# Two-slot buffering of the attention probabilities, with the sync engine's waits and the vector engine's slot order reworked

A Trainium2 kernel in raw Bass, reviewed for correctness before it was run.

## The reference

~~~python
import numpy as np
import jax
import jax.numpy as jnp
def _softmax(x, axis=-1):
    return jax.nn.softmax(x, axis=axis)
def _gelu(x):
    return jax.nn.gelu(x, approximate=True)
def _silu(x):
    return jax.nn.silu(x)
def _sigmoid(x):
    return jax.nn.sigmoid(x)
def _layernorm(x, axis=-1, eps=1e-5):
    m = jnp.mean(x, axis=axis, keepdims=True)
    v = jnp.var(x, axis=axis, keepdims=True)
    return (x - m) / jnp.sqrt(v + eps)
def _scatter_add(tgt, idx, src, axis=0):
    return tgt.at[idx].add(src)
def _segment_sum(src, seg, n):
    return jax.ops.segment_sum(src, seg, n)
kernel_name = 'mk_adj_preln_d2_adj_512_28f7ba'
def setup_inputs(seed: int = 0):
    np.random.seed(seed)
    _w = jnp.asarray
    def _rec_inputs():
        import jax
        import jax.numpy as jnp
        _gk = jax.random.key(seed)
        x = -0.001547 + 1.001 * jax.random.normal(jax.random.fold_in(_gk, 1), (128, 128, 512), jnp.float32)
        _w = (1.0 + jnp.arange(128, dtype=jnp.float32)) ** -0.5
        _w = _w / _w.mean()
        _pij = jnp.clip(0.125 * _w[:, None] * _w[None, :], 0.0, 1.0)
        _a = jax.random.uniform(jax.random.fold_in(_gk, 2), (128, 128)) < _pij
        _a = jnp.logical_or(_a, jnp.swapaxes(_a, -1, -2))
        _a = jnp.logical_or(_a, jnp.eye(128, dtype=bool))
        _af = _a.astype(jnp.float32)
        _af = _af * jax.random.uniform(jax.random.fold_in(_gk, 3), (128, 128), jnp.float32, 0.05, 0.237401)
        adj = _af
        return x, adj
    x, adj = _rec_inputs()
    def _L0_gnn_setup():
        import jax, jax.numpy as jnp
        import numpy as np
        key = jax.random.key(seed)
        k1, k2, k3, k4 = jax.random.split(key, 4)
        B, D, N = (4, 128, 512)
        scale = 1.0 / np.sqrt(2 * D)
        x = jax.random.normal(k1, (B, D, N), dtype=jnp.float32)
        W1 = jax.random.normal(k2, (D, D), dtype=jnp.float32) * scale
        W2 = jax.random.normal(k3, (D, D), dtype=jnp.float32) * scale
        b = jax.random.normal(k4, (D,), dtype=jnp.float32) * scale
        return {'x': x, 'W1': W1, 'W2': W2, 'b': b}
    _L0_gnn_all = _L0_gnn_setup()
    _L0_gnn_in = {k: v for k, v in _L0_gnn_all.items() if k in ('b', )}
    del _L0_gnn_all
    def _L1_gnn_setup():
        import jax, jax.numpy as jnp
        import numpy as np
        B, N, D = (4, 2048, 512)
        H, HD = (8, 64)
        key = jax.random.key(seed)
        ks = jax.random.split(key, 6)
        x = jax.random.normal(ks[0], (B, N, D), dtype=jnp.float32)
        adj = (jax.random.uniform(ks[1], (N, N)) < 0.1).astype(jnp.float32)
        adj = jnp.maximum(adj, jnp.eye(N, dtype=jnp.float32))
        s = 0.02
        Wq = jax.random.normal(ks[2], (D, H * HD), dtype=jnp.float32) * s
        Wk = jax.random.normal(ks[3], (D, H * HD), dtype=jnp.float32) * s
        Wv = jax.random.normal(ks[4], (D, H * HD), dtype=jnp.float32) * s
        bq = jnp.zeros((H * HD,), dtype=jnp.float32)
        bk = jnp.zeros((H * HD,), dtype=jnp.float32)
        bv = jnp.zeros((H * HD,), dtype=jnp.float32)
        return {'x': x, 'adj': adj, 'Wq': Wq, 'bq': bq, 'Wk': Wk, 'bk': bk, 'Wv': Wv, 'bv': bv}
    _L1_gnn_all = _L1_gnn_setup()
    _L1_gnn_in = {k: v for k, v in _L1_gnn_all.items() if k in ('Wq', 'bq', 'Wk', 'bk', 'Wv', 'bv', )}
    del _L1_gnn_all
    return {
        "x": x,
        "adj": adj,
        "L0_gnn_b": _L0_gnn_in["b"],
        "L1_gnn_Wq": _L1_gnn_in["Wq"],
        "L1_gnn_bq": _L1_gnn_in["bq"],
        "L1_gnn_Wk": _L1_gnn_in["Wk"],
        "L1_gnn_bk": _L1_gnn_in["bk"],
        "L1_gnn_Wv": _L1_gnn_in["Wv"],
        "L1_gnn_bv": _L1_gnn_in["bv"],
    }
def reference(x, adj, L0_gnn_b, L1_gnn_Wq, L1_gnn_bq, L1_gnn_Wk, L1_gnn_bk, L1_gnn_Wv, L1_gnn_bv):
    import jax
    import jax.numpy as jnp
    def _L0_gnn_ref(x, W1, W2, b):
        import jax, jax.numpy as jnp
        import numpy as np
        A = jnp.einsum('od,bdn->bon', W1, x)
        C = jnp.einsum('od,bdn->bon', W2, x) + b[None, :, None]
        pre = A[:, :, None, :] + (C - A)[:, :, :, None]
        out = jnp.max(jax.nn.relu(pre), axis=-1)
        return out
    def _L1_gnn_ref(x, adj, Wq, bq, Wk, bk, Wv, bv):
        import jax, jax.numpy as jnp
        import numpy as np
        B, N, D = (4, 2048, 512)
        H, HD = (8, 64)
        b, n, _ = x.shape
        q = (x @ Wq + bq).reshape(b, n, H, HD)
        k = (x @ Wk + bk).reshape(b, n, H, HD)
        v = (x @ Wv + bv).reshape(b, n, H, HD)
        scores = jnp.einsum('bihd,bjhd->bhij', q, k) / jnp.sqrt(jnp.float32(HD))
        mask = jnp.where(adj == 0, jnp.float32(-1000000000.0), jnp.float32(0.0))
        scores = scores + mask[None, None, :, :]
        weights = jax.nn.softmax(scores, axis=-1)
        out = jnp.einsum('bhij,bjhd->bihd', weights, v)
        return out.reshape(b, n, H * HD)
    h = jnp.maximum(_layernorm(x, axis=-1), 0.0)
    x = x + _L0_gnn_ref(h, adj, adj, L0_gnn_b)
    h = jnp.maximum(_layernorm(x, axis=-1), 0.0)
    x = x + _L1_gnn_ref(h, adj, L1_gnn_Wq, L1_gnn_bq, L1_gnn_Wk, L1_gnn_bk, L1_gnn_Wv, L1_gnn_bv)
    return x
_drawn_inputs = setup_inputs
def setup_inputs(seed=0):
    import zlib
    import numpy as np
    out = dict(_drawn_inputs(seed))
    spreads = {'L1_gnn_bq': (0.0, 0.8), 'L1_gnn_bk': (0.0, 0.8), 'L1_gnn_bv': (0.0, 0.302)}
    factors = {'L0_gnn_b': 3.242, 'L1_gnn_Wq': 8.0, 'L1_gnn_Wk': 8.0}
    for name, (base, spread) in spreads.items():
        noise = np.random.default_rng([zlib.crc32(name.encode()), seed]).standard_normal(out[name].shape)
        drawn = base * np.exp(spread * noise) if base else spread * noise
        out[name] = jnp.asarray(drawn.astype(out[name].dtype))
    for name, factor in factors.items():
        out[name] = (out[name] * factor).astype(out[name].dtype)
    return out
~~~

## The kernel before

This version passed the check below.

~~~python
from contextlib import ExitStack
import numpy as np
import concourse.bass as bass
from concourse import mybir
ALU = mybir.AluOpType
ACT = mybir.ActivationFunctionType
F32 = mybir.dt.float32
F16 = mybir.dt.float16
U32 = mybir.dt.uint32
AX = mybir.AxisListType
P = 128
H, HD = 8, 64
GROUP = 4
RING = 8
H_SCALE = 2.0 ** 11
W_SCALE = 2.0 ** 14
P_SCALE = 2.0 ** -21
BIAS_SHARE = 2.0 ** -8
EXP_BITS = 0x7F800000
LOAD_AHEAD, MOMENTS_AHEAD, NORM_AHEAD, TURN_AHEAD, PREP_AHEAD, X1_AHEAD = 8, 6, 5, 5, 4, 1
ATTN_BEHIND, OUT_BEHIND, STORE_BEHIND = 5, 6, 7
def graph_layers(nc, x, adj, b0, wq, bq, wk, bk, wv, bv, out):
    B, N, D = x.shape
    assert N == P and D == H * HD and B % (2 * GROUP) == 0
    KC = D // P
    VW = HD + 1
    VP = HD + 2
    with ExitStack() as ctx:
        def sb(name, shape, dt=F32):
            return ctx.enter_context(nc.sbuf_tensor(name, shape, dt))
        def ps(name, shape, dt=F32):
            return ctx.enter_context(nc.psum_tensor(name, shape, dt))
        def sem(name):
            return ctx.enter_context(nc.semaphore(name))
        ident = sb("ident", [P, P])
        ones = sb("ones", [P, P])
        adj_sb = sb("adj_sb", [P, P])
        mask8 = sb("mask8", [P, P])
        adjT = sb("adjT", [P, 2, P], F16)
        w_raw = sb("w_raw", [P, 3, KC, D])
        w16 = sb("w16", [P, 3, 2, KC, D], F16)
        bqk = sb("bqk", [P, 2, KC])
        b0_col = sb("b0_col", [P, 1])
        bv_rows = sb("bv_rows", [P, D])
        peak = sb("peak", [P, 4])
        peak_all = sb("peak_all", [P, 4])
        peak_min = sb("peak_min", [P, 4])
        pow2 = sb("pow2", [P, 4])
        pow2_inv = sb("pow2_inv", [P, 4])
        pow2_inv15 = sb("pow2_inv15", [P, 4])
        pow2_invx = sb("pow2_invx", [P, 4])
        up = sb("up", [P, 4])
        down = sb("down", [P, 4])
        undo = sb("undo", [P, 3])
        redo = sb("redo", [P, 2])
        score_scale = sb("score_scale", [P, 1])
        bqk_peak = sb("bqk_peak", [P, 2])
        w_peak = sb("w_peak", [P, 2])
        bqk_up = sb("bqk_up", [P, 2, KC])
        minus_half = sb("minus_half", [P, 1])
        eps = sb("eps", [P, 1])
        plus_minus = sb("plus_minus", [P, 2])
        x_in = sb("x_in", [P, RING, D])
        xbv = sb("xbv", [P, D])
        x1 = sb("x1", [P, RING, D])
        y = sb("y", [P, 2, D])
        stats = sb("stats", [P, 2, 6])
        mean_var = sb("mean_var", [P, 2, 2])
        var_eps = sb("var_eps", [P, 2, 1])
        inv_std = sb("inv_std", [P, 2, 1])
        h_mul = sb("h_mul", [P, 2, 2])
        h_add = sb("h_add", [P, 2, 1])
        h32 = sb("h32", [P, 2, D])
        h16 = sb("h16", [P, 4, 2, D], F16)
        hT = sb("hT", [P, 2, 2, KC, GROUP, P], F16)
        a_max = sb("a_max", [P, RING, 1])
        c_col = sb("c_col", [P, RING, 1])
        qk32 = sb("qk32", [P, 2, GROUP * P])
        qkT = sb("qkT", [P, 2, 2, 2, KC, GROUP, P], F16)
        v16 = sb("v16", [P, 2, 2, GROUP, H, VP], F16)
        masked = sb("masked", [P, H, P])
        row_max = sb("row_max", [P, H])
        shifted = sb("shifted", [P, H, P])
        probs = sb("probs", [P, H, P])
        probs16 = sb("probs16", [P, 2, H, P], F16)
        probsT = sb("probsT", [P, 2, H, P], F16)
        inv_sum = sb("inv_sum", [P, 2, H // 2])
        out_scale = sb("out_scale", [P, 2, H // 2])
        attn = sb("attn", [P, 2, D])
        proj = ps("proj", [P, 4, 512])
        A_BANK, V_BANK = 2, 3
        sc = ps("sc", [P, 2, 512])
        o_ps = ps("o_ps", [P, 2, 512])
        o_view = o_ps[:, :, 0:H // 2 * VW].rearrange("p t (h e) -> p t h e", e=VW)
        x_loaded = [sem(f"x_loaded{i}") for i in range(RING)]
        y_stored = [sem(f"y_stored{i}") for i in range(2)]
        adj_loaded, bias_loaded = sem("adj_loaded"), sem("bias_loaded")
        w_loaded = [sem(f"w_loaded{j}") for j in range(3)]
        ident_step, pool_const = sem("ident_step"), sem("pool_const")
        peak_done, peak_all_done, scale_step, scale_done = sem("peak_done"), sem("peak_all_done"), sem("scale_step"), sem("scale_done")
        w_peak_done, down_done, undo_done, redo_done, bias_done, score_scale_done = (
            sem("w_peak_done"), sem("down_done"), sem("undo_done"), sem("redo_done"), sem("bias_done"), sem("score_scale_done"))
        mask_done, adjT_ready, heads_done, rests_done = sem("mask_done"), sem("adjT_ready"), sem("heads_done"), sem("rests_done")
        bn_done, mv_done, norm_step, norm_done = sem("bn_done"), sem("mv_done"), sem("norm_step"), sem("norm_done")
        h32_done, h_head_done, h_rest_done = sem("h32_done"), sem("h_head_done"), sem("h_rest_done")
        hT_done = [sem(f"hT_done{i}") for i in range(GROUP)]
        a_ready, a_evac = sem("a_ready"), sem("a_evac")
        qk_ready, qk_evac, qk_head_done, qk_rest_done = sem("qk_ready"), sem("qk_evac"), sem("qk_head_done"), sem("qk_rest_done")
        v_ready, v_head_done, v_evac = sem("v_ready"), sem("v_head_done"), sem("v_evac")
        s_ready, masked_done, max_done, shifted_done, probs_done = (
            sem("s_ready"), sem("masked_done"), sem("max_done"), sem("shifted_done"), sem("probs_done"))
        probs_head_done, probs_rest_done, probsT_done = sem("probs_head_done"), sem("probs_rest_done"), sem("probsT_done")
        o_ready, inv_sum_done, out_scale_done, o_evac = sem("o_ready"), sem("inv_sum_done"), sem("out_scale_done"), sem("o_evac")
        c_done, xc_done, x1_done, y_done = sem("c_done"), sem("xc_done"), sem("x1_done"), sem("y_done")
        def wait(eng, s, count):
            if not isinstance(count, int) or count > 0:
                eng.wait_ge(s, count)
        def in_range(base, k):
            return not isinstance(base, int) or 0 <= base + k < B
        def qk_place(k, u, part):
            return qkT[:, k // GROUP % 2, part, u // KC, u % KC, :, :].rearrange("p g n -> p (g n)")
        MATRICES = (3, 0, 2, 1)
        TAIL = [(B, k) for k in range(-ATTN_BEHIND, 0)]
        pairs_of_banks = (sc, proj[:, 0:2, :])
        def wait_transposed(eng, base, k):
            eng.wait_ge(hT_done[k % GROUP], 4 * (base + k - k % GROUP) + 16)
        def slots(eng, slot, after_first=None):
            for k in range(RING):
                slot(0, k)
                if k == 0 and after_first:
                    after_first()
            with eng.Fori(RING, B - 2 * RING + 1, RING) as base:
                for k in range(RING):
                    slot(base, k)
            for k in range(RING):
                slot(B - RING, k)
        block = ctx.enter_context(nc.Block())
        @block.sync
        def _(sp):
            def load(base, k):
                if in_range(base, k):
                    wait(sp, x1_done, base + k - RING + 1)
                    sp.dma_start(x_in[:, k % RING, :], x[base + k, :, :]).then_inc(x_loaded[k % RING], 16)
            def store(base, k):
                if in_range(base, k):
                    sp.wait_ge(y_done, base + k + 1)
                    sp.dma_start(out[base + k, :, :], y[:, k % 2, :]).then_inc(y_stored[k % 2], 16)
            load(0, 0)
            sp.dma_start(adj_sb[:, :], adj).then_inc(adj_loaded, 16)
            for k in range(1, PREP_AHEAD):
                load(0, k)
            for j, w in ((0, wq), (2, wv), (1, wk)):
                sp.dma_start(w_raw[:, j, :, :], w.rearrange("(c p) n -> p c n", p=P)).then_inc(w_loaded[j], 16)
            for k in range(PREP_AHEAD, LOAD_AHEAD):
                load(0, k)
            def transpose(base, k):
                if in_range(base, k):
                    sp.dma_start_transpose(
                        hT[:, k // GROUP % 2, :, :, k % GROUP, :].rearrange("p s c n -> p (s c) n"),
                        h16[:, k % 4, :, :].rearrange("p s n -> p (s n)")).then_inc(hT_done[k % GROUP], 16)
            def transpose_probs(base, k):
                if in_range(base, k):
                    sp.dma_start_transpose(probsT[:, :, :, :].rearrange("p s h n -> p (s h) n"),
                                           probs16[:, :, :, :].rearrange("p s h n -> p (s h n)")).then_inc(probsT_done, 16)
            def slot(base, k):
                if isinstance(base, int):
                    load(base, k + LOAD_AHEAD)
                else:
                    sp.wait_ge(o_evac, base + k - OUT_BEHIND + 1)
                    sp.dma_start(x_in[:, k % RING, :], x[base + k + LOAD_AHEAD, :, :]).then_inc(x_loaded[k % RING], 16)
                if isinstance(base, int) and in_range(base, k - ATTN_BEHIND):
                    sp.wait_ge(probs_rest_done, base + k - ATTN_BEHIND + 1)
                    wait(sp, o_ready, base + k - ATTN_BEHIND)
                transpose_probs(base, k - ATTN_BEHIND)
                if isinstance(base, int) and in_range(base, k + TURN_AHEAD):
                    m = base + k + TURN_AHEAD
                    sp.wait_ge(h_rest_done, m + 1)
                    wait(sp, qk_ready, 2 * (m - m % GROUP - GROUP))
                    wait(sp, v_ready, m + 1 - 2 * GROUP)
                transpose(base, k + TURN_AHEAD)
                store(base, k - STORE_BEHIND)
            for k in range(TURN_AHEAD):
                sp.wait_ge(h_rest_done, k + 1)
                transpose(0, k)
            slots(sp, slot)
            for k in range(-ATTN_BEHIND, 0):
                sp.wait_ge(probs_rest_done, B + k + 1)
                sp.wait_ge(o_ready, B + k)
                transpose_probs(B, k)
                store(B, k - 2)
            store(B, -2)
            store(B, -1)
            for k in range(2):
                sp.wait_ge(y_stored[k], 16 * (B // 2))
        @block.gpsimd
        def _(pool):
            pool.memset(ident[:, :], 0.0).then_inc(ident_step, 1)
            pool.memset(minus_half[:, :], -0.5).then_inc(pool_const, 1)
            pool.memset(eps[:, :], 1e-5).then_inc(pool_const, 1)
            pool.memset(plus_minus[:, 0:1], H_SCALE).then_inc(pool_const, 1)
            pool.memset(plus_minus[:, 1:2], -H_SCALE).then_inc(pool_const, 1)
            pool.wait_ge(ident_step, 1)
            pool.affine_select(out=ident[:, :], in_=ident[:, :], compare_op=ALU.not_equal, fill=1.0, base=0,
                               pattern=[[-1, P]], channel_multiplier=1).then_inc(ident_step, 1)
            pool.wait_ge(pool_const, 4)
            def norm_scales(base, k):
                if in_range(base, k):
                    r = k % 2
                    m = base + k
                    pool.wait_ge(mv_done, m + 1)
                    pool.tensor_tensor(var_eps[:, r, :], mean_var[:, r, 1:2], eps[:, :], ALU.add).then_inc(norm_step, 1)
                    pool.wait_ge(norm_step, 3 * m + 1)
                    pool.tensor_tensor(inv_std[:, r, :], var_eps[:, r, :], minus_half[:, :],
                                       ALU.pow).then_inc(norm_step, 1)
                    pool.wait_ge(norm_step, 3 * m + 2)
                    wait(pool, h_head_done, m - 1)
                    wait(pool, h32_done, m - 1)
                    pool.tensor_tensor(h_mul[:, r, :], inv_std[:, r, :].to_broadcast([P, 2]), plus_minus[:, :],
                                       ALU.mult).then_inc(norm_step, 1)
                    pool.wait_ge(norm_step, 3 * m + 3)
                    pool.tensor_tensor(h_add[:, r, :], mean_var[:, r, 0:1], h_mul[:, r, 1:2],
                                       ALU.mult).then_inc(norm_done, 1)
            def rest(base, k):
                if in_range(base, k):
                    pool.wait_ge(h32_done, base + k + 1)
                    pool.wait_ge(h_head_done, base + k + 1)
                    if in_range(base, k - 4):
                        pool.wait_ge(a_ready, base + k - 3)
                        wait_transposed(pool, base, k - 4)
                    pool.tensor_tensor(h16[:, k % 4, 1, :], h32[:, k % 2, :], h16[:, k % 4, 0, :],
                                       ALU.subtract).then_inc(h_rest_done, 1)
            def finish(base, k):
                if in_range(base, k):
                    m = base + k
                    pool.wait_ge(o_evac, m + 1)
                    pool.wait_ge(x1_done, m + 1)
                    wait(pool, y_stored[k % 2], (m - k % 2) * 8)
                    pool.tensor_tensor(y[:, k % 2, :], attn[:, k % 2, :], x1[:, k % RING, :],
                                       ALU.add).then_inc(y_done, 1)
            def add_c(base, k):
                if in_range(base, k):
                    m = base + k
                    wait(pool, y_done, m - RING + 1)
                    wait(pool, x1_done, m)
                    pool.tensor_tensor(xbv[:, :], x_in[:, k % RING, :], bv_rows[:, :], ALU.add).then_inc(xc_done, 1)
                    pool.wait_ge(xc_done, m + 1)
                    pool.wait_ge(c_done, m + 1)
                    pool.tensor_tensor(x1[:, k % RING, :], xbv[:, :],
                                       c_col[:, k % RING, :].to_broadcast([P, D]), ALU.add).then_inc(x1_done, 1)
            def qk_rest(base, k, u):
                if in_range(base, k):
                    count = 2 * (base + k) + u % 2 + 1
                    pool.wait_ge(qk_evac, count)
                    pool.wait_ge(qk_head_done, count)
                    pool.tensor_tensor(qk_place(k, u, 1), qk32[:, u % 2, :], qk_place(k, u, 0),
                                       ALU.subtract).then_inc(qk_rest_done, 1)
            def peak_over_rows(i):
                c = MATRICES[i]
                pool.wait_ge(peak_done, i + 1)
                pool.partition_all_reduce(peak_all[:, c:c + 1], peak[:, c:c + 1], P,
                                          bass.bass_isa.ReduceOp.max).then_inc(peak_all_done, 1)
            norm_scales(0, 0)
            peak_over_rows(0)
            norm_scales(0, 1)
            rest(0, 0)
            norm_scales(0, 2)
            rest(0, 1)
            norm_scales(0, 3)
            rest(0, 2)
            peak_over_rows(1)
            rest(0, 3)
            peak_over_rows(2)
            norm_scales(0, 4)
            rest(0, 4)
            norm_scales(0, 5)
            peak_over_rows(3)
            pool.wait_ge(bias_loaded, 64)
            for k in range(X1_AHEAD):
                add_c(0, k)
            assert (NORM_AHEAD, MOMENTS_AHEAD) == (5, 6)
            def slot(base, k):
                u = 2 * (k % GROUP)
                add_c(base, k + X1_AHEAD)
                rest(base, k + NORM_AHEAD)
                qk_rest(base, k, u)
                norm_scales(base, k + MOMENTS_AHEAD)
                qk_rest(base, k, u + 1)
                finish(base, k - OUT_BEHIND)
            slots(pool, slot)
            for k in range(-OUT_BEHIND, 0):
                finish(B, k)
        @block.scalar
        def _(act):
            def normalise(base, k):
                if in_range(base, k):
                    m = base + k
                    act.wait_ge(norm_done, m + 1)
                    wait(act, h_rest_done, m - 1)
                    if in_range(base, k - 4):
                        act.wait_ge(a_ready, m - 3)
                        wait_transposed(act, base, k - 4)
                    args = dict(scale=h_mul[:, k % 2, 0:1], bias=h_add[:, k % 2, :])
                    nc.scalar.activation(h32[:, k % 2, :], x_in[:, k % RING, :], ACT.Relu, **args).then_inc(h32_done, 1)
                    nc.scalar.activation(h16[:, k % 4, 0, :], x_in[:, k % RING, :], ACT.Relu, **args).then_inc(h_head_done, 1)
            def qk_out(base, k, u):
                if in_range(base, k):
                    count = 2 * (base + k) + u % 2 + 1
                    if isinstance(base, int) and base == 0 and k % GROUP % 2 == 0 and k < GROUP:
                        act.wait_ge(bias_done, u // KC + 1)
                    act.wait_ge(qk_ready, count)
                    place = proj[:, u % 2, :]
                    bias = bqk_up[:, u // KC, u % KC:u % KC + 1]
                    nc.scalar.activation(qk_place(k, u, 0), place, ACT.Identity, scale=P_SCALE, bias=bias).then_inc(qk_head_done, 1)
                    wait(act, qk_rest_done, count - 2)
                    nc.scalar.activation(qk32[:, u % 2, :], place, ACT.Identity, scale=P_SCALE, bias=bias).then_inc(qk_evac, 1)
            def v_head(base, k):
                if in_range(base, k):
                    act.wait_ge(v_ready, base + k + 1)
                    nc.scalar.activation(v16[:, 0, k // GROUP % 2, k % GROUP, :, 0:HD],
                                         proj[:, V_BANK, :].rearrange("p (h d) -> p h d", d=HD),
                                         ACT.Copy, scale=P_SCALE).then_inc(v_head_done, 1)
            def exps(base, k):
                if in_range(base, k):
                    m = base + k
                    act.wait_ge(shifted_done, m + 1)
                    wait(act, probsT_done, m * 16)
                    nc.scalar.activation(probs16[:, 0, :, :], shifted[:, :, :], ACT.Exp, scale=HD ** -0.5).then_inc(probs_head_done, 1)
                    wait(act, probs_rest_done, m)
                    nc.scalar.activation(probs[:, :, :], shifted[:, :, :], ACT.Exp, scale=HD ** -0.5).then_inc(probs_done, 1)
            def c_of(base, k):
                if in_range(base, k):
                    m = base + k
                    if isinstance(base, int) and m == 0:
                        act.wait_ge(down_done, 1)
                    act.wait_ge(a_evac, m + 1)
                    wait(act, x1_done, m - RING + 1)
                    nc.scalar.activation(c_col[:, k % RING, :], a_max[:, k % RING, :], ACT.Relu, scale=down[:, 3:4],
                                         bias=b0_col[:, :]).then_inc(c_done, 1)
            def w_head(j, batch):
                act.wait_ge(scale_done, batch + 1)
                nc.scalar.activation(w16[:, j, 0, :, :], w_raw[:, j, :, :], ACT.Identity, scale=up[:, j:j + 1]).then_inc(heads_done, 1)
            act.dma_start(b0_col[:, :], b0.rearrange("(p a) -> p a", a=1)).then_inc(bias_loaded, 16)
            act.dma_start(bqk[:, 0, :], bq.rearrange("(c p) -> p c", p=P), allow_slow_non_contiguous=True).then_inc(bias_loaded, 16)
            act.dma_start(bqk[:, 1, :], bk.rearrange("(c p) -> p c", p=P), allow_slow_non_contiguous=True).then_inc(bias_loaded, 16)
            act.dma_start(bv_rows[:, :], bv.partition_broadcast(P)).then_inc(bias_loaded, 16)
            normalise(0, 0)
            act.wait_ge(scale_done, 1)
            act.wait_ge(adjT_ready, 1)
            nc.scalar.activation(adjT[:, 0, :], proj[:, A_BANK, 0:P], ACT.Identity, scale=up[:, 3:4]).then_inc(heads_done, 1)
            for k in range(1, PREP_AHEAD):
                normalise(0, k)
            w_head(0, 1)
            normalise(0, 4)
            w_head(2, 2)
            act.wait_ge(bias_loaded, 64)
            for k in range(X1_AHEAD):
                c_of(0, k)
            def slot(base, k):
                u = 2 * (k % GROUP)
                v_head(base, k - 1)
                c_of(base, k + X1_AHEAD)
                normalise(base, k + NORM_AHEAD)
                qk_out(base, k, u)
                exps(base, k - ATTN_BEHIND)
                qk_out(base, k, u + 1)
            slots(act, slot, after_first=lambda: w_head(1, 3))
            v_head(B, -1)
            for graph in TAIL:
                exps(*graph)
        @block.vector
        def _(dve):
            def stats_of(base, k):
                if in_range(base, k):
                    m = base + k
                    dve.wait_ge(x_loaded[k % RING], 16 * 1 + (m - k % RING) * 2)
                    nc.vector.bn_stats(stats[:, k % 2, :], x_in[:, k % RING, :]).then_inc(bn_done, 1)
            def moments_wait(base, k):
                if in_range(base, k):
                    dve.wait_ge(bn_done, base + k + 1)
                    wait(dve, norm_done, base + k - 1)
            def moments_of(base, k):
                if in_range(base, k):
                    nc.vector.bn_aggr(mean_var[:, k % 2, :], stats[:, k % 2, :]).then_inc(mv_done, 1)
            def adjacency_out(base, k):
                if in_range(base, k):
                    m = base + k
                    dve.wait_ge(a_ready, m + 1)
                    wait(dve, c_done, m - RING + 1)
                    nc.vector.tensor_reduce(a_max[:, k % RING, :], proj[:, A_BANK, :], AX.X, ALU.max).then_inc(a_evac, 1)
            def v_rest(base, k):
                if in_range(base, k):
                    dve.wait_ge(v_head_done, base + k + 1)
                    nc.vector.scalar_tensor_tensor(
                        v16[:, 1, k // GROUP % 2, k % GROUP, :, 0:HD],
                        proj[:, V_BANK, :].rearrange("p (h d) -> p h d", d=HD), P_SCALE,
                        v16[:, 0, k // GROUP % 2, k % GROUP, :, 0:HD], ALU.mult, ALU.subtract).then_inc(v_evac, 1)
            def probs_rest(base, k):
                if in_range(base, k):
                    dve.wait_ge(probs_head_done, base + k + 1)
                    dve.wait_ge(probs_done, base + k + 1)
                    nc.vector.tensor_tensor(probs16[:, 1, :, :], probs[:, :, :], probs16[:, 0, :, :],
                                            ALU.subtract).then_inc(probs_rest_done, 1)
            def softmax_shift(base, k, banks=sc):
                if in_range(base, k):
                    m = base + k
                    wait(dve, shifted_done, m)
                    dve.wait_ge(s_ready, m + 1)
                    nc.vector.scalar_tensor_tensor(masked[:, :, :], banks[:, :, :].rearrange("p t (h n) -> p (t h) n", n=P),
                                                   score_scale[:, :], mask8[:, :].unsqueeze(1).to_broadcast([P, H, P]),
                                                   ALU.mult, ALU.add).then_inc(masked_done, 1)
                    dve.wait_ge(masked_done, m + 1)
                    nc.vector.tensor_reduce(row_max[:, :], masked[:, :, :], AX.X, ALU.max).then_inc(max_done, 1)
                    dve.wait_ge(max_done, m + 1)
                    wait(dve, probs_done, m)
                    nc.vector.tensor_tensor(shifted[:, :, :], masked[:, :, :],
                                            row_max[:, :].unsqueeze(2).to_broadcast([P, H, P]), ALU.subtract).then_inc(shifted_done, 1)
            def attention_out(base, k):
                if in_range(base, k):
                    m = base + k
                    if in_range(base, k + OUT_BEHIND + NORM_AHEAD):
                        dve.wait_ge(h_rest_done, m + OUT_BEHIND + NORM_AHEAD + 1)
                    dve.wait_ge(o_ready, m + 1)
                    nc.vector.reciprocal(inv_sum[:, :, :], o_view[:, :, :, HD]).then_inc(inv_sum_done, 1)
                    dve.wait_ge(inv_sum_done, m + 1)
                    nc.vector.tensor_scalar(out_scale[:, :, :], inv_sum[:, :, :], undo[:, 2:3], None,
                                            ALU.mult).then_inc(out_scale_done, 1)
                    dve.wait_ge(out_scale_done, m + 1)
                    wait(dve, y_done, m - 1)
                    nc.vector.tensor_tensor(attn[:, k % 2, :].rearrange("p (t h d) -> p t h d", t=2, d=HD),
                                            o_view[:, :, :, 0:HD],
                                            out_scale[:, :, :].unsqueeze(3).to_broadcast([P, 2, H // 2, HD]),
                                            ALU.mult).then_inc(o_evac, 1)
            def moments(k):
                stats_of(0, k)
                moments_wait(0, k)
                moments_of(0, k)
            def w_peak_of(j, i):
                dve.wait_ge(w_loaded[j], 16)
                flat = w_raw[:, j, :, :].rearrange("p c n -> p (c n)")
                if j == 2:
                    nc.vector.tensor_reduce(peak[:, 2:3], flat, AX.X, ALU.max, apply_absolute_value=True).then_inc(peak_done, 1)
                    return
                nc.vector.tensor_reduce(w_peak[:, j:j + 1], flat, AX.X, ALU.max, apply_absolute_value=True).then_inc(w_peak_done, 1)
                dve.wait_ge(w_peak_done, 2 + j)
                nc.vector.scalar_tensor_tensor(peak[:, j:j + 1], bqk_peak[:, j:j + 1], BIAS_SHARE, w_peak[:, j:j + 1],
                                               ALU.mult, ALU.max).then_inc(peak_done, 1)
            def scales_of(i):
                c = slice(MATRICES[i], MATRICES[i] + 1)
                dve.wait_ge(peak_all_done, i + 1)
                nc.vector.tensor_scalar(peak_min[:, c], peak_all[:, c], 2.0 ** -40, None, ALU.max).then_inc(scale_step, 1)
                dve.wait_ge(scale_step, 5 * i + 1)
                nc.vector.tensor_scalar(pow2[:, c].bitcast(U32), peak_min[:, c].bitcast(U32), EXP_BITS, None,
                                        ALU.bitwise_and).then_inc(scale_step, 1)
                dve.wait_ge(scale_step, 5 * i + 2)
                nc.vector.reciprocal(pow2_inv[:, c], pow2[:, c]).then_inc(scale_step, 1)
                dve.wait_ge(scale_step, 5 * i + 3)
                nc.vector.tensor_scalar(pow2_inv15[:, c], pow2_inv[:, c], 1.5, None, ALU.mult).then_inc(scale_step, 1)
                dve.wait_ge(scale_step, 5 * i + 4)
                nc.vector.tensor_scalar(pow2_invx[:, c].bitcast(U32), pow2_inv15[:, c].bitcast(U32), EXP_BITS, None,
                                        ALU.bitwise_and).then_inc(scale_step, 1)
                dve.wait_ge(scale_step, 5 * i + 5)
                nc.vector.tensor_scalar(down[:, c], pow2[:, c], 1.0 / (W_SCALE * H_SCALE), None, ALU.mult).then_inc(down_done, 1)
                nc.vector.tensor_scalar(up[:, c], pow2_invx[:, c], W_SCALE, None, ALU.mult).then_inc(scale_done, 1)
            def projection_scales(j, i):
                dve.wait_ge(down_done, i + 1)
                nc.vector.tensor_scalar(undo[:, j:j + 1], down[:, j:j + 1], 1.0 / P_SCALE, None, ALU.mult).then_inc(undo_done, 1)
                if j < 2:
                    dve.wait_ge(scale_done, i + 1)
                    nc.vector.tensor_scalar(redo[:, j:j + 1], up[:, j:j + 1], H_SCALE * P_SCALE, None, ALU.mult).then_inc(redo_done, 1)
                    dve.wait_ge(redo_done, j + 1)
                    nc.vector.tensor_scalar(bqk_up[:, j, :], bqk[:, j, :], redo[:, j:j + 1], None, ALU.mult).then_inc(bias_done, 1)
            def w_rest(j, i):
                dve.wait_ge(heads_done, i + 1)
                nc.vector.scalar_tensor_tensor(w16[:, j, 1, :, :].rearrange("p c n -> p (c n)"),
                                               w_raw[:, j, :, :].rearrange("p c n -> p (c n)"), up[:, j:j + 1],
                                               w16[:, j, 0, :, :].rearrange("p c n -> p (c n)"),
                                               ALU.mult, ALU.subtract).then_inc(rests_done, 1)
            moments(0)
            dve.wait_ge(adj_loaded, 16)
            nc.vector.tensor_reduce(peak[:, 3:4], adj_sb[:, :], AX.X, ALU.max, apply_absolute_value=True).then_inc(peak_done, 1)
            moments(1)
            scales_of(0)
            moments(2)
            dve.wait_ge(scale_done, 1)
            dve.wait_ge(heads_done, 1)
            nc.vector.scalar_tensor_tensor(adjT[:, 1, :], proj[:, A_BANK, 0:P], up[:, 3:4], adjT[:, 0, :],
                                           ALU.mult, ALU.subtract).then_inc(rests_done, 1)
            nc.vector.tensor_scalar(mask8[:, :], adj_sb[:, :], 0.0, -8e9, ALU.is_equal, ALU.mult).then_inc(mask_done, 1)
            nc.vector.memset(v16[:, 0, :, :, :, HD:VW].rearrange("p a g h e -> p (a g h) e"), 1.0).then_inc(mask_done, 1)
            moments(3)
            dve.wait_ge(bias_loaded, 64)
            nc.vector.tensor_reduce(bqk_peak[:, :], bqk[:, :, :], AX.X, ALU.max, apply_absolute_value=True).then_inc(w_peak_done, 1)
            adjacency_out(0, 0)
            w_peak_of(0, 1)
            adjacency_out(0, 1)
            scales_of(1)
            adjacency_out(0, 2)
            w_peak_of(2, 2)
            w_rest(0, 1)
            projection_scales(0, 1)
            adjacency_out(0, 3)
            moments(4)
            scales_of(2)
            w_peak_of(1, 3)
            w_rest(2, 2)
            projection_scales(2, 2)
            moments(5)
            scales_of(3)
            projection_scales(1, 3)
            dve.wait_ge(mask_done, 2)
            dve.wait_ge(undo_done, 3)
            def k_rest():
                w_rest(1, 3)
                nc.vector.tensor_tensor(score_scale[:, :], undo[:, 0:1], undo[:, 1:2], ALU.mult).then_inc(score_scale_done, 1)
                dve.wait_ge(score_scale_done, 1)
            def slot(base, k):
                softmax_shift(base, k - ATTN_BEHIND)
                v_rest(base, k - 1)
                stats_of(base, k + MOMENTS_AHEAD)
                moments_wait(base, k + MOMENTS_AHEAD)
                adjacency_out(base, k + PREP_AHEAD)
                moments_of(base, k + MOMENTS_AHEAD)
                probs_rest(base, k - ATTN_BEHIND)
                attention_out(base, k - OUT_BEHIND)
            slots(dve, slot, after_first=k_rest)
            v_rest(B, -1)
            softmax_shift(*TAIL[0], pairs_of_banks[0])
            for i, (base, k) in enumerate(TAIL):
                if i + 1 < len(TAIL):
                    softmax_shift(*TAIL[i + 1], pairs_of_banks[(i + 1) % 2])
                probs_rest(base, k)
                attention_out(base, k - 1)
            attention_out(*TAIL[-1])
        @block.tensor
        def _(pe):
            PAIRS = ((0, 0), (0, 1), (1, 0))
            def adjacency(base, k):
                if in_range(base, k):
                    pe.wait_ge(h_rest_done, base + k + 1)
                    wait(pe, a_evac, base + k)
                    for i, (s, t) in enumerate(PAIRS):
                        last = nc.tensor.matmul(proj[:, A_BANK, :], adjT[:, s, :], h16[:, k % 4, t, :],
                                                start=(i == 0), stop=(i == 2))
                    last.then_inc(a_ready, 1)
            def qk_chunk(base, k, u):
                if in_range(base, k):
                    if u == 0:
                        for i in range(GROUP):
                            wait_transposed(pe, base, k + i)
                    if isinstance(base, int) and base == 0 and k < GROUP:
                        pe.wait_ge(rests_done, 2 if u < KC else 4)
                    wait(pe, qk_evac, 2 * (base + k) - 1 + u % 2)
                    j, col = u // KC, u % KC
                    for c in range(KC):
                        for i, (s, t) in enumerate(PAIRS):
                            last = nc.tensor.matmul(proj[:, u % 2, :], w16[:, j, s, c, col * P:(col + 1) * P],
                                                    hT[:, k // GROUP % 2, t, c, :, :].rearrange("p g n -> p (g n)"),
                                                    start=(c == 0 and i == 0), stop=(c == KC - 1 and i == 2))
                    last.then_inc(qk_ready, 1)
            def v_rows(base, k):
                if in_range(base, k):
                    if isinstance(base, int) and base + k == 0:
                        pe.wait_ge(rests_done, 3)
                    wait(pe, v_evac, base + k)
                    for c in range(KC):
                        for i, (s, t) in enumerate(PAIRS):
                            last = nc.tensor.matmul(proj[:, V_BANK, :], hT[:, k // GROUP % 2, s, c, k % GROUP, :],
                                                    w16[:, 2, t, c, :], start=(c == 0 and i == 0),
                                                    stop=(c == KC - 1 and i == 2))
                    last.then_inc(v_ready, 1)
            def scores(base, k, banks=sc):
                if in_range(base, k):
                    m = base + k
                    pe.wait_ge(qk_rest_done, 2 * (m - k % GROUP + GROUP))
                    if banks is sc:
                        wait(pe, masked_done, m)
                    for c in range(KC):
                        for i, (s, t) in enumerate(PAIRS):
                            for half in range(2):
                                rows = slice(half * HD, half * HD + HD)
                                last = nc.tensor.matmul(banks[:, half, c * P:(c + 1) * P],
                                                        qkT[rows, k // GROUP % 2, s, 0, c, k % GROUP, :],
                                                        qkT[rows, k // GROUP % 2, t, 1, c, k % GROUP, :],
                                                        start=(i == 0), stop=(i == 2))
                    last.then_inc(s_ready, 1)
            def probs_times_v(base, k):
                if in_range(base, k):
                    m = base + k
                    pe.wait_ge(probsT_done, (m + 1) * 16)
                    pe.wait_ge(v_evac, m + 1)
                    wait(pe, o_evac, m)
                    for h in range(H):
                        for i, (s, t) in enumerate(PAIRS):
                            w = HD if t else VW
                            last = nc.tensor.matmul(o_view[:, h // 4, h % 4, 0:w], probsT[:, s, h % 2 * 4 + h // 2, :],
                                                    v16[:, t, k // GROUP % 2, k % GROUP, h, 0:w],
                                                    start=(i == 0), stop=(i == 2))
                    last.then_inc(o_ready, 1)
            pe.wait_ge(ident_step, 2)
            pe.wait_ge(adj_loaded, 16)
            nc.tensor.transpose(proj[:, A_BANK, 0:P], adj_sb[:, :], ident[:, :]).then_inc(adjT_ready, 1)
            pe.wait_ge(rests_done, 1)
            for k in range(PREP_AHEAD):
                adjacency(0, k)
            def slot(base, k):
                u = 2 * (k % GROUP)
                scores(base, k - ATTN_BEHIND)
                qk_chunk(base, k, u)
                qk_chunk(base, k, u + 1)
                probs_times_v(base, k - OUT_BEHIND)
                adjacency(base, k + PREP_AHEAD)
                v_rows(base, k)
            slots(pe, slot)
            scores(*TAIL[0])
            pe.wait_ge(qk_evac, 2 * B)
            scores(*TAIL[1], pairs_of_banks[1])
            probs_times_v(B, -OUT_BEHIND)
            for i, (base, k) in enumerate(TAIL):
                if i + 2 < len(TAIL):
                    pe.wait_ge(masked_done, base + k + 1)
                    scores(*TAIL[i + 2], pairs_of_banks[i % 2])
                probs_times_v(base, k)
_INS = ["x", "adj", "L0_gnn_b", "L1_gnn_Wq", "L1_gnn_bq", "L1_gnn_Wk", "L1_gnn_bk", "L1_gnn_Wv", "L1_gnn_bv"]
def kernel(**inputs):
    import concourse.bacc as _bacc
    from concourse.bass_utils import run_bass_kernel_spmd as _run
    nc = _bacc.Bacc("TRN2", target_bir_lowering=False, num_devices=1)
    arrays, args = {}, []
    for name in _INS:
        a = np.ascontiguousarray(inputs[name])
        arrays[f"in_{name}"] = a
        args.append(nc.dram_tensor(f"in_{name}", a.shape, mybir.dt.from_np(a.dtype), kind="ExternalInput").ap())
    out = nc.dram_tensor("out_x", inputs["x"].shape, F32, kind="ExternalOutput").ap()
    graph_layers(nc, *args, out)
    r = _run(nc, [arrays], core_ids=[0])
    return r.results[0]["out_x"]
~~~

## The change

The change gives `probs16` and `probsT` a second slot chosen by `k % 2`. The exponentials and the DMA transpose of one graph can then run while the previous graph's transposed probabilities are still being used by the matmuls. The sync engine now names each dependency itself (`probs_rest_done`, `o_ready`, `x1_done`, `h_rest_done`, `qk_ready`, `v_ready`) instead of inheriting them all through `o_evac`. On the vector engine `probs_rest` moves earlier in the slot and the extra `h_rest_done` wait in `attention_out` goes, so that the transpose starts sooner.

~~~diff
--- before.py
+++ after.py
@@ -81,10 +81,10 @@
         masked = sb("masked", [P, H, P])
         row_max = sb("row_max", [P, H])
         shifted = sb("shifted", [P, H, P])
         probs = sb("probs", [P, H, P])
-        probs16 = sb("probs16", [P, 2, H, P], F16)
-        probsT = sb("probsT", [P, 2, H, P], F16)
+        probs16 = sb("probs16", [P, 2, 2, H, P], F16)
+        probsT = sb("probsT", [P, 2, 2, H, P], F16)
         inv_sum = sb("inv_sum", [P, 2, H // 2])
         out_scale = sb("out_scale", [P, 2, H // 2])
         attn = sb("attn", [P, 2, D])
         proj = ps("proj", [P, 4, 512])
@@ -159,34 +159,28 @@
                         hT[:, k // GROUP % 2, :, :, k % GROUP, :].rearrange("p s c n -> p (s c) n"),
                         h16[:, k % 4, :, :].rearrange("p s n -> p (s n)")).then_inc(hT_done[k % GROUP], 16)
             def transpose_probs(base, k):
                 if in_range(base, k):
-                    sp.dma_start_transpose(probsT[:, :, :, :].rearrange("p s h n -> p (s h) n"),
-                                           probs16[:, :, :, :].rearrange("p s h n -> p (s h n)")).then_inc(probsT_done, 16)
+                    sp.wait_ge(probs_rest_done, base + k + 1)
+                    wait(sp, o_ready, base + k - 1)
+                    sp.dma_start_transpose(probsT[:, k % 2, :, :, :].rearrange("p s h n -> p (s h) n"),
+                                           probs16[:, k % 2, :, :, :].rearrange("p s h n -> p (s h n)")).then_inc(probsT_done, 16)
             def slot(base, k):
-                if isinstance(base, int):
+                transpose_probs(base, k - ATTN_BEHIND)
+                if in_range(base, k + LOAD_AHEAD):
                     load(base, k + LOAD_AHEAD)
-                else:
-                    sp.wait_ge(o_evac, base + k - OUT_BEHIND + 1)
-                    sp.dma_start(x_in[:, k % RING, :], x[base + k + LOAD_AHEAD, :, :]).then_inc(x_loaded[k % RING], 16)
-                if isinstance(base, int) and in_range(base, k - ATTN_BEHIND):
-                    sp.wait_ge(probs_rest_done, base + k - ATTN_BEHIND + 1)
-                    wait(sp, o_ready, base + k - ATTN_BEHIND)
-                transpose_probs(base, k - ATTN_BEHIND)
-                if isinstance(base, int) and in_range(base, k + TURN_AHEAD):
-                    m = base + k + TURN_AHEAD
-                    sp.wait_ge(h_rest_done, m + 1)
-                    wait(sp, qk_ready, 2 * (m - m % GROUP - GROUP))
-                    wait(sp, v_ready, m + 1 - 2 * GROUP)
+                if in_range(base, k + TURN_AHEAD):
+                    ahead = k + TURN_AHEAD
+                    sp.wait_ge(h_rest_done, base + ahead + 1)
+                    wait(sp, qk_ready, 2 * (base + ahead - ahead % GROUP - GROUP))
+                    wait(sp, v_ready, base + ahead + 1 - 2 * GROUP)
                 transpose(base, k + TURN_AHEAD)
                 store(base, k - STORE_BEHIND)
             for k in range(TURN_AHEAD):
                 sp.wait_ge(h_rest_done, k + 1)
                 transpose(0, k)
             slots(sp, slot)
             for k in range(-ATTN_BEHIND, 0):
-                sp.wait_ge(probs_rest_done, B + k + 1)
-                sp.wait_ge(o_ready, B + k)
                 transpose_probs(B, k)
                 store(B, k - 2)
             store(B, -2)
             store(B, -1)
@@ -322,10 +316,10 @@
             def exps(base, k):
                 if in_range(base, k):
                     m = base + k
                     act.wait_ge(shifted_done, m + 1)
-                    wait(act, probsT_done, m * 16)
-                    nc.scalar.activation(probs16[:, 0, :, :], shifted[:, :, :], ACT.Exp, scale=HD ** -0.5).then_inc(probs_head_done, 1)
+                    wait(act, probsT_done, (m - 1) * 16)
+                    nc.scalar.activation(probs16[:, k % 2, 0, :, :], shifted[:, :, :], ACT.Exp, scale=HD ** -0.5).then_inc(probs_head_done, 1)
                     wait(act, probs_rest_done, m)
                     nc.scalar.activation(probs[:, :, :], shifted[:, :, :], ACT.Exp, scale=HD ** -0.5).then_inc(probs_done, 1)
             def c_of(base, k):
                 if in_range(base, k):
@@ -397,9 +391,9 @@
             def probs_rest(base, k):
                 if in_range(base, k):
                     dve.wait_ge(probs_head_done, base + k + 1)
                     dve.wait_ge(probs_done, base + k + 1)
-                    nc.vector.tensor_tensor(probs16[:, 1, :, :], probs[:, :, :], probs16[:, 0, :, :],
+                    nc.vector.tensor_tensor(probs16[:, k % 2, 1, :, :], probs[:, :, :], probs16[:, k % 2, 0, :, :],
                                             ALU.subtract).then_inc(probs_rest_done, 1)
             def softmax_shift(base, k, banks=sc):
                 if in_range(base, k):
                     m = base + k
@@ -416,10 +410,8 @@
                                             row_max[:, :].unsqueeze(2).to_broadcast([P, H, P]), ALU.subtract).then_inc(shifted_done, 1)
             def attention_out(base, k):
                 if in_range(base, k):
                     m = base + k
-                    if in_range(base, k + OUT_BEHIND + NORM_AHEAD):
-                        dve.wait_ge(h_rest_done, m + OUT_BEHIND + NORM_AHEAD + 1)
                     dve.wait_ge(o_ready, m + 1)
                     nc.vector.reciprocal(inv_sum[:, :, :], o_view[:, :, :, HD]).then_inc(inv_sum_done, 1)
                     dve.wait_ge(inv_sum_done, m + 1)
                     nc.vector.tensor_scalar(out_scale[:, :, :], inv_sum[:, :, :], undo[:, 2:3], None,
@@ -517,11 +509,11 @@
                 softmax_shift(base, k - ATTN_BEHIND)
                 v_rest(base, k - 1)
                 stats_of(base, k + MOMENTS_AHEAD)
                 moments_wait(base, k + MOMENTS_AHEAD)
+                probs_rest(base, k - ATTN_BEHIND)
                 adjacency_out(base, k + PREP_AHEAD)
                 moments_of(base, k + MOMENTS_AHEAD)
-                probs_rest(base, k - ATTN_BEHIND)
                 attention_out(base, k - OUT_BEHIND)
             slots(dve, slot, after_first=k_rest)
             v_rest(B, -1)
             softmax_shift(*TAIL[0], pairs_of_banks[0])
@@ -591,9 +583,9 @@
                     wait(pe, o_evac, m)
                     for h in range(H):
                         for i, (s, t) in enumerate(PAIRS):
                             w = HD if t else VW
-                            last = nc.tensor.matmul(o_view[:, h // 4, h % 4, 0:w], probsT[:, s, h % 2 * 4 + h // 2, :],
+                            last = nc.tensor.matmul(o_view[:, h // 4, h % 4, 0:w], probsT[:, k % 2, s, h % 2 * 4 + h // 2, :],
                                                     v16[:, t, k // GROUP % 2, k % GROUP, h, 0:w],
                                                     start=(i == 0), stop=(i == 2))
                     last.then_inc(o_ready, 1)
             pe.wait_ge(ident_step, 2)
~~~

## The check

The check is the build for the chip, then a run in the instruction-level simulator with its race detector on. The run must end, and the outputs must be finite and agree with the reference within bounds. The ways it can end:

A. it passes
B. a data race: two accesses to the same memory (SBUF, PSUM or DRAM) that nothing orders, a PSUM bank conflict among them
C. a semaphore race: a wait that different increments can meet, or an increment or clear that is not ordered with a wait and can change what the wait sees
D. deadlock or hang: instructions wait on each other for ever, whether the build finds the cycle, the simulator stops, or the run times out
E. NaN or inf turns up in an output or on the way
F. wrong values: finite, but they differ from the reference by more than the check allows
G. a read of memory that was never written or still holds another tile's data, or an access out of bounds
H. the build refuses the kernel: no space, an operand or instruction that the hardware rules do not allow, or a check of the builder such as low-precision accumulation
I. the chip stops the program with an error

## The review, before the run

**Least trusted: `probsT_done`.** Every probability transpose still adds 16 to this one semaphore.

Before the change, transpose m waited for `o_ready >= m`. That means `probs_times_v(m-1)` had finished, and it had itself waited for `probsT_done >= 16*m`. Transpose m-1 had therefore landed before transpose m was issued.

Now the wait is `wait(sp, o_ready, base + k - 1)`, which proves only that transpose m-2 landed. A search for another path ordering transpose m-1 before transpose m, with n = m+5 as the slot, finds none:
- `exps(m)` waits for `(m - 1) * 16`, which covers transpose m-2.
- DVE runs `probs_rest(m)` before `attention_out(m-1)`. The last `attention_out` before it is m-2.
- PE runs `scores(m)` and both `qk_chunk` calls of slot n before `probs_times_v(m-1)`.
- `v_head(n-1)` waits for `v_rows(n-1)`, which follows only `probs_times_v(m-2)`.
- The earlier SP waits on `h_rest_done`, `v_ready`, `x1_done` and `y_done` all reach older work.

Concretely, transpose 1 needs `probs_rest_done >= 2`, and its `o_ready` count is 0, so that wait is dropped. Transposes 0 and 1 may both be in flight when PE waits for `probsT_done >= 16` in `probs_times_v(0)`. Eight increments from each would satisfy it. `exps(2)` has the same threshold and the same ambiguity.

The Trainium skill's "DMA: Bandwidth & Descriptors" says completion is not FIFO per issuing engine. It asks for one semaphore per in-flight slot. The kernel's other reused DMA semaphores obey this. `x_loaded` has eight, `y_stored` two and `hT_done` four, and each next DMA is issued only after the previous one on that semaphore was observed. `bias_loaded` is shared by four DMAs but is waited for only at its total of 64. The buffers were doubled here and the semaphore was not.

**Buffer reuse, if the count is taken as in order.** `probs16[m%2]` is rewritten after transpose m-2. `probsT[m%2]` is rewritten after `probs_times_v(m-2)`. Single-slot `probs` is still guarded by `wait(act, probs_rest_done, m)`. Values would come out right.

**Parity.** All users index with the shifted k. B and the loop bases are even, and Python gives `-5 % 2 == 1`, matching graph 123. Safe.

**`x_in` reload.** `load` waits for `x1_done >= base+k+1`. That follows `c_done`, `a_evac`, `h_rest_done`, both normalise activations and the statistics. Every reader of the slot is finished. Indices end at 112+7+8 = 127. Safe.

**`hT` reuse.** The explicit `qk_ready` and `v_ready` waits cover group G-2 and graph m-8. Counts of 0 or below are skipped in the first trips. Safe.

**Removed DVE wait.** It served the SP loop's inherited ordering, which is now explicit. PE, Pool and Act hold their own waits. Safe.

**Deadlock.** SP slot n waits only on work of slot n or earlier on the other engines. DVE's earlier `probs_rest(n-5)` needs Act's `exps(n-5)`, which needs `shifted_done(n-5)` (first in the DVE slot), transpose n-7 and PE's first QK chunk of slot n. `adjacency_out` and `moments_of`, now later, are not needed by any of these. No cycle, and the tail has none either.

**Space.** The large tensors total 207,872 bytes per partition. Small ones add about 1 KiB, giving about 204 KiB. The Trainium skill's "SBUF — State Buffer" gives about 208 KiB usable. It fits.

**PSUM, matmul flags, numerics and transpose shapes.** Banks and arithmetic are unchanged. Each transpose still moves 2048 fp16 columns into 16 blocks, all from the SP stream.

In simulated time the earlier transpose probably finishes first, so a pass needs the detector to accept same-queue order. The kernel's separate semaphores for same-queue loads suggest that it does not.

Chances: A 22, B 6, C 64, D 3, E 0.5, F 1.5, G 1, H 1.5, I 0.5.

Forecast: C.

## The result

The version failed with a semaphore race.

~~~text
SemaphoreRace: SP (I-107) increments semaphore 158:probsT_done from 16 to 32 and is not ordered after PE (I-3242)'s wait for it >= 16, which can be met by SP (I-99) (incremented it to 16) and also by this update: on hardware the wait may pass after either.
~~~

## The repair

A later version passed the same check. Against the failing version:

~~~diff
--- before.py
+++ after.py
@@ -109,7 +109,8 @@
         v_ready, v_head_done, v_evac = sem("v_ready"), sem("v_head_done"), sem("v_evac")
         s_ready, masked_done, max_done, shifted_done, probs_done = (
             sem("s_ready"), sem("masked_done"), sem("max_done"), sem("shifted_done"), sem("probs_done"))
-        probs_head_done, probs_rest_done, probsT_done = sem("probs_head_done"), sem("probs_rest_done"), sem("probsT_done")
+        probs_head_done, probs_rest_done = sem("probs_head_done"), sem("probs_rest_done")
+        probsT_done = [sem(f"probsT_done{i}") for i in range(2)]
         o_ready, inv_sum_done, out_scale_done, o_evac = sem("o_ready"), sem("inv_sum_done"), sem("out_scale_done"), sem("o_evac")
         c_done, xc_done, x1_done, y_done = sem("c_done"), sem("xc_done"), sem("x1_done"), sem("y_done")
         def wait(eng, s, count):
@@ -155,6 +156,10 @@
                 load(0, k)
             def transpose(base, k):
                 if in_range(base, k):
+                    m = base + k
+                    sp.wait_ge(h_rest_done, m + 1)
+                    wait(sp, qk_ready, 2 * (m - m % GROUP - GROUP))
+                    wait(sp, v_ready, m + 1 - 2 * GROUP)
                     sp.dma_start_transpose(
                         hT[:, k // GROUP % 2, :, :, k % GROUP, :].rearrange("p s c n -> p (s c) n"),
                         h16[:, k % 4, :, :].rearrange("p s n -> p (s n)")).then_inc(hT_done[k % GROUP], 16)
@@ -163,22 +168,16 @@
                     sp.wait_ge(probs_rest_done, base + k + 1)
                     wait(sp, o_ready, base + k - 1)
                     sp.dma_start_transpose(probsT[:, k % 2, :, :, :].rearrange("p s h n -> p (s h) n"),
-                                           probs16[:, k % 2, :, :, :].rearrange("p s h n -> p (s h n)")).then_inc(probsT_done, 16)
+                                           probs16[:, k % 2, :, :, :].rearrange("p s h n -> p (s h n)")).then_inc(probsT_done[k % 2], 16)
             def slot(base, k):
                 transpose_probs(base, k - ATTN_BEHIND)
-                if in_range(base, k + LOAD_AHEAD):
-                    load(base, k + LOAD_AHEAD)
-                if in_range(base, k + TURN_AHEAD):
-                    ahead = k + TURN_AHEAD
-                    sp.wait_ge(h_rest_done, base + ahead + 1)
-                    wait(sp, qk_ready, 2 * (base + ahead - ahead % GROUP - GROUP))
-                    wait(sp, v_ready, base + ahead + 1 - 2 * GROUP)
+                load(base, k + LOAD_AHEAD)
                 transpose(base, k + TURN_AHEAD)
                 store(base, k - STORE_BEHIND)
             for k in range(TURN_AHEAD):
-                sp.wait_ge(h_rest_done, k + 1)
                 transpose(0, k)
-            slots(sp, slot)
+            for k in range(B):
+                slot(0, k)
             for k in range(-ATTN_BEHIND, 0):
                 transpose_probs(B, k)
                 store(B, k - 2)
@@ -317,7 +316,7 @@
                 if in_range(base, k):
                     m = base + k
                     act.wait_ge(shifted_done, m + 1)
-                    wait(act, probsT_done, (m - 1) * 16)
+                    wait(act, probsT_done[k % 2], (m - k % 2) * 8)
                     nc.scalar.activation(probs16[:, k % 2, 0, :, :], shifted[:, :, :], ACT.Exp, scale=HD ** -0.5).then_inc(probs_head_done, 1)
                     wait(act, probs_rest_done, m)
                     nc.scalar.activation(probs[:, :, :], shifted[:, :, :], ACT.Exp, scale=HD ** -0.5).then_inc(probs_done, 1)
@@ -578,7 +577,7 @@
             def probs_times_v(base, k):
                 if in_range(base, k):
                     m = base + k
-                    pe.wait_ge(probsT_done, (m + 1) * 16)
+                    pe.wait_ge(probsT_done[k % 2], (m - k % 2) * 8 + 16)
                     pe.wait_ge(v_evac, m + 1)
                     wait(pe, o_evac, m)
                     for h in range(H):
~~~

## Which parts matter

Each of these was run through the same check:

- only the part of the repair at lines 158 to 158 (from `sp.dma_start_transpose(`) of the failing version: failed with a semaphore race, as before
- only the part of the repair at lines 179 to 181 (from `sp.wait_ge(h_rest_done, k + 1)`) of the failing version: failed with a data race ("RaceCondition: Single-core race (core 0) / READ(h16) without proper synchronization with prior op WRITE(h16) which is Activation instruction #6, but this READ is only synchronized with Activation instructions through #0. The current op is SDMA packets on HWDGE queue of SP (qSPDynamicHW) engines 0,1,2,3,4,5,6,7,8,9,10,11,12,13,14,15 (#12 on engine 0). / Prior Instruction I-2364 : ACT Activation out=[dt.float16@h16_set:[[4096, 128], [1, 512]]] in=[dt.float32@x_in_set:[[4096, 128], [1, 512]], dt.float32@h_add_set:[[2, 128], [1, 1]], dt.float32@h_mul_set:[[4")
- the repair without its part at lines 158 to 158 (from `sp.dma_start_transpose(`) of the failing version: failed with a data race ("RaceCondition: Single-core race (core 0) / READ(h16) without proper synchronization with prior op WRITE(h16) which is Activation instruction #6, but this READ is only synchronized with Activation instructions through #0. The current op is SDMA packets on HWDGE queue of SP (qSPDynamicHW) engines 0,1,2,3,4,5,6,7,8,9,10,11,12,13,14,15 (#12 on engine 0). / Prior Instruction I-2001 : ACT Activation out=[dt.float16@h16_set:[[4096, 128], [1, 512]]] in=[dt.float32@x_in_set:[[4096, 128], [1, 512]], dt.float32@h_add_set:[[2, 128], [1, 1]], dt.float32@h_mul_set:[[4")

## Why

**The fault.** All probability transposes add 16 to one semaphore, `probsT_done`, and the change lets two of them be outstanding with nothing between them.

Before the change, in the trips with a plain integer base, the sync engine held transpose m behind `wait(sp, o_ready, base + k - ATTN_BEHIND)`, a count of m. In the `Fori` body the wait on `o_evac` reached the same count m. `o_ready >= m` means that `probs_times_v(m-1)` had run, and that call had already passed its own wait for transpose m-1. Each increment therefore came after the wait on the one before it.

The change writes `wait(sp, o_ready, base + k - 1)`, where the shifted k makes the count m-1. That bound suits the two slots of `probsT`, because `probs_times_v(m-2)` has finished with the slot. It proves nothing about transpose m-1.

**How the message comes about.** PE waits with `pe.wait_ge(probsT_done, (m + 1) * 16)`. A count of 16 belongs to m = 0, so I-3242 is that wait. The update to 16 (I-99) is transpose 0, and the update from 16 to 32 (I-107) is transpose 1.

For transpose 1 the `o_ready` count is 0, so `wait` emits nothing. What remains is `probs_rest_done >= 2`. DVE runs `probs_rest(1)` ahead of `attention_out(0)` in the same slot, and nothing that `probs_rest(1)` needs passes through `probs_times_v(0)`. I-107 is thus unordered against PE's wait, and its partial increments may help to meet it.

`exps(2)` waits for the same value, 16, on the scalar engine. The message does not name that wait.

**What removes it.** The repair makes `probsT_done` a pair indexed by `k % 2`. PE waits for `(m - k % 2) * 8 + 16`, which gives 16, 16, 32, 32 for m = 0 to 3. `exps` waits for `(m - k % 2) * 8`, which for m = 2 and 3 is 16, the landing of transposes 0 and 1.

The next increment on the same semaphore is transpose m+2. It waits for `o_ready >= m+1`, so `probs_times_v(m)` has passed its wait. It also waits for `probs_rest_done >= m+3`, so the scalar engine's wait in `exps(m+2)` has passed too. This cures the fault and does not merely quiet the check: only one DMA per semaphore can be outstanding against a given wait.

**What does not.** Adding the `h_rest_done`, `qk_ready` and `v_ready` waits to `transpose` leaves `probsT_done` alone. Run by itself, that part failed with the semaphore race as before.

The part at lines 179 to 181, alone, gave a data race on `h16`. It unrolls the sync engine's loop and deletes the prologue's `sp.wait_ge(h_rest_done, k + 1)` while `transpose` has no wait of its own. The repair without the moved waits failed on `h16` in the same way. These waits are therefore needed in `transpose` only because the repair takes them out of their old places.

**Not settled.** The semaphore split was not run alone. That it removes the reported race follows from the code. Whether unrolling the sync engine's loop is needed for a pass is also open, but I-99 and I-107 are transposes 0 and 1, which the old `slots` already unrolled. Restoring the `o_ready` count to m should also remove the race, at the cost of overlapping the transpose with the previous graph's matmuls (not run).

## On a chip

Harm is possible on a chip: the Trainium skill's "DMA: Bandwidth & Descriptors" says that two DMAs in flight on one semaphore can fill a count before the first has fully landed, and reports stale partitions from this on trn2. Here PE could read a half-written `probsT` slot, or the scalar engine could overwrite `probs16` while its transpose still reads it. Whether two transposes really overlap in this kernel depends on timing that nothing shown measures.

## The review in hindsight

The forecast was right, and the message confirms the pair that the review named: "Transposes 0 and 1 may both be in flight when PE waits for `probsT_done >= 16` in `probs_times_v(0)`."

The deciding step was to ask what the new `o_ready` count proves, "only that transpose m-2 landed", and then to look through each engine's slot order for another path from transpose m-1 to transpose m. Comparing with the kernel's other reused DMA semaphores turned a suspicion into a forecast.

One statement is too broad. "Before the change, transpose m waited for `o_ready >= m`" holds only for integer bases. In the `Fori` body the order came from `sp.wait_ge(o_evac, base + k - OUT_BEHIND + 1)`, which is also a count of m, so the conclusion stands.

## What to carry to other kernels

When a buffer filled by DMA gets a second slot, check whether its completion semaphore got one too. A wait relaxed by one trip to suit the new slot may also have been what kept only one DMA outstanding per semaphore. For each threshold, find the next DMA that increments the same semaphore and name the wait that holds it until the earlier threshold has been observed. If there is none, use one semaphore per slot, recompute every threshold from the per-slot count, and make the same check again for each slot's semaphore.
